# A change to a kernel

A Trainium2 kernel in raw Bass. Each change is traced through the code before it is run; then its result is given, and at the end why.

## The inputs

From the reference program:

~~~python
kernel_name = 'mk_adaln_ffn_d2_seqx_r8_380e8b'
~~~

The reference program's inputs, by name, type and shape:

~~~text
x: float32 [128, 32, 512]
cond_128: float32 [128, 128]
fside_S_0: float32 [32]
L0_cond_W0: float32 [128, 128]
L0_cond_b0: float32 [128]
L0_cond_W1: float32 [128, 128]
L0_cond_b1: float32 [128]
L0_cond_W2: float32 [128, 8]
L0_cond_b2: float32 [8]
L0_cond_weight: float32 [8, 32, 32, 1]
L0_cond_bias_k: float32 [8, 32]
L0_ffn_W_base: float32 [512, 512]
L0_ffn_b_base: float32 [512]
L0_ffn_lora_A: float32 [16, 8, 512]
L0_ffn_lora_B: float32 [16, 512, 8]
L0_ffn_router_W: float32 [16, 512]
L0_ffn_router_b: float32 [16]
L0_ffn_domain_prior: float32 [16]
L0_ffn_active: int32 [4]
L1_cond_weight: float32 [32, 8, 9]
L1_cond_c_weight: float32 [32, 128]
L1_ffn_base_W: float32 [512, 512]
L1_ffn_gate_W: float32 [28, 512]
L1_ffn_lora_A: float32 [28, 8, 512]
L1_ffn_lora_B: float32 [28, 512, 8]
~~~

## The kernel

This version passes the check below. Parts that the changes do not touch are left out, as marked.

~~~python
import numpy as np
import concourse.bass as bass
from concourse import mybir
from contextlib import ExitStack
P = 128
BATCH, CH, D = 128, 32, 512
BT = P // CH
NT = BATCH // BT
HC = D // P
NPH, NQ = 4, D // 4
GROUPS, GC, TAPS = 4, 8, 9
CG = BT * GROUPS
WIN = 12
KIM = WIN * GC
KC = KIM + BT
NQP = NQ + 2
E0, ACT0, R = 16, 4, 8
L0N = ACT0 * R
ZS = R + 1
Z0N = ACT0 * ZS
E1 = 28
L1N = E1 * R
H1N = L1N + E1
HB = L1N // 2
K1 = HB
K0 = 3 * L0N + 5
MK = 8
UA = 3
PHASED_OUT = True
SCALING = 2.0
EPS = 1e-12
UNROLL, LAG = 4, 2
C_COND, C_W0, C_W1, C_W2, C_B2, C_B0, C_B1, C_FS, C_CW = 0, 128, 256, 384, 392, 400, 401, 402, 434
C_END = C_CW + CH
class Tile:
    def __init__(self, i, c):
        self.i, self.c = i, c
    def __add__(self, n):
        return Tile(self.i, self.c + n)
    def n(self):
        return self.c if self.i is None else self.i * UNROLL + self.c
    def mod(self, m):
        return self.c % m
    def over(self, m):
        return self.c // m if self.i is None else self.i * (UNROLL // m) + self.c // m
    def count(self, of=1, part=1):
        return self.c * of + part if self.i is None else self.i * (UNROLL * of) + (self.c * of + part)
    def live(self):
        return self.i is not None or 0 <= self.c < NT
def steps(engine, step, first, last, loop_from, loops):
    for c in range(first, loop_from):
        step(Tile(None, c))
    with engine.Fori(0, loops) as i:
        for u in range(UNROLL):
            step(Tile(i, loop_from + u))
    for c in range(loop_from + loops * UNROLL, last + 1):
        step(Tile(None, c))
def build(nc, x, xt, pack, kw, rows_a, rows_b, router, active, b_base, w0, w1, a1, b1, wc, out):
    f32, f32r, i32, u32 = mybir.dt.float32, mybir.dt.float32r, mybir.dt.int32, mybir.dt.uint32
    ALU = mybir.AluOpType
    ACT = mybir.ActivationFunctionType
    X = mybir.AxisListType.X
    ctx = ExitStack()
    with ctx:
        def sb(name, shape, dt=f32):
            return ctx.enter_context(nc.sbuf_tensor(name, shape, dt))
        def pb(name, banks=1):
            return ctx.enter_context(nc.psum_tensor(name, [P, banks * 512], f32))
        def sem(name):
            return ctx.enter_context(nc.semaphore(name))
        scratch = nc.dram_tensor("x1_scratch", (NT, P, NPH, NQP), f32, kind="Internal").ap()
# ... lines 72 to 74 left out
        b1_sb = sb("b1_sb", [K1, 2, D])
# ... lines 76 to 89 left out
        b1_hi = sb("b1_hi", [K1, 2, D], f32r)
        b1_lo = sb("b1_lo", [K1, 2, D], f32r)
# ... lines 92 to 95 left out
        ones = sb("ones", [P, P])
        ones_r = sb("ones_r", [P, P], f32r)
        a0 = sb("a0", [P, HC, Z0N])
        minus_lo_row = sb("minus_lo_row", [P, 1])
        iota_e_i = sb("iota_e_i", [P, E1], i32)
        iota_e = sb("iota_e", [P, E1])
        m1 = sb("m1", [P, BATCH])
        m2 = sb("m2", [P, BATCH])
        am = sb("am", [P, MK])
        am_max = sb("am_max", [P, 1])
        am_exp = sb("am_exp", [P, MK])
        am_sum = sb("am_sum", [P, 1])
        am_rec = sb("am_rec", [P, 1])
        att = sb("att", [P, MK])
        att_t = sb("att_t", [P, BATCH])
        beta0 = sb("beta0", [P, NT])
        beta1 = sb("beta1", [P, CH])
        beta1_rows = sb("beta1_rows", [KC, NT, CH])
        beta5 = sb("beta5", [P, NT, 5])
        rs0 = sb("rs0", [P, Z0N])
        prior = sb("prior", [1, E0])
        prior_log = sb("prior_log", [1, E0])
        vall = sb("vall", [1, E0])
        vact = sb("vact", [1, ACT0])
        vrow = sb("vrow", [P, ACT0])
        z_add = sb("z_add", [P, NT, Z0N])
        x_sb = sb("x_sb", [P, 4, D])
        xt_sb = sb("xt_sb", [P, 4, HC * P])
        xt_hi = sb("xt_hi", [P, 2, HC * P], f32r)
        xt_lo = sb("xt_lo", [P, 2, HC * P], f32r)
        u_hi = sb("u_hi", [P, 4, Z0N + D], f32r)
        u_lo = sb("u_lo", [P, 4, Z0N + D], f32r)
        mix_hi = sb("mix_hi", [P, 4, P], f32r)
        mix_lo = sb("mix_lo", [P, 4, P], f32r)
        z0 = sb("z0", [P, Z0N])
        z0_nmax = sb("z0_nmax", [P, 1])
        z0_exp = sb("z0_exp", [P, ACT0])
        z0_sum = sb("z0_sum", [P, 1])
# ... lines 134 to 143 left out
        logits = sb("logits", [P, E1])
# ... lines 145 to 159 left out
        p_u, p_y0, p_chy, p_t = pb("p_u", 2), pb("p_y0", 2), pb("p_chy", 3), pb("p_t")
# ... lines 161 to 164 left out
        NY = D // 2
        ZA, ZB, ZE = 512 - Z0N - NY, 512, 512 + NY
        HALVES = {"a": (slice(ZA, ZB), slice(0, Z0N + NY)), "b": (slice(ZB, ZE), slice(Z0N + NY, Z0N + D))}
        p_z0 = p_y0[:, ZA:ZA + Z0N]
# ... lines 169 to 185 left out
        beta1_mm, beta1_done, beta0_mm, beta0_done = sem("beta1_mm"), sem("beta1_done"), sem("beta0_mm"), sem("beta0_done")
        beta1_moved, wc_beta_done = sem("beta1_moved"), sem("wc_beta_done")
        mix_mm, mix_act_done, mix_dve_done = sem("mix_mm"), sem("mix_act_done"), sem("mix_dve_done")
        raw_act_done, mix_rest_done = sem("raw_act_done"), sem("mix_rest_done")
# ... lines 190 to 196 left out
        b1_hi_done, b1_lo_done = sem("b1_hi_done"), sem("b1_lo_done")
        zrow_mm, rs0_done, vlog_done, vall_done = sem("zrow_mm"), sem("rs0_done"), sem("vlog_done"), sem("vall_done")
        vrow_done, z_mul_done, z_add_done = sem("vrow_done"), sem("z_mul_done"), sem("z_add_done")
        beta5_ones, beta5_hi, beta5_lo, beta5_done = sem("beta5_ones"), sem("beta5_hi"), sem("beta5_lo"), sem("beta5_done")
# ... lines 201 to 206 left out
        z0_mm, z0_done, z0_nmax_done, z0_exp_done = sem("z0_mm"), sem("z0_done"), sem("z0_nmax_done"), sem("z0_exp_done")
        z0_rec_done, alpha_done, g0_done, g0_hi_done = sem("z0_rec_done"), sem("alpha_done"), sem("g0_done"), sem("g0_hi_done")
        g0_lo_done, g0_beta_done = sem("g0_lo_done"), sem("g0_beta_done")
# ... lines 210 to 220 left out
        def is_last(tile):
            return tile.i is None and tile.c == NT - 1
        def at(tile, c):
            return tile.i is None and tile.c == c
        def y1_bank(tile):
            return p_u[:, 0:512] if is_last(tile) else p_y1
        def after(eng, semaphore, tile, ahead=0, of=1, part=1):
            t = tile + ahead
            if t.live():
                eng.wait_ge(semaphore, t.count(of, part))
        def after_dma(eng, semaphores, tile, ahead=0, count=16):
            t = tile + ahead
            if t.live():
                m = len(semaphores)
                eng.wait_ge(semaphores[t.mod(m)], (t.over(m) + 1) * count)
        p_mlp, p_vrow = p_y0[:, 512:512 + P], p_y0[:, 680:680 + ACT0]
        p_am, p_att, p_beta0 = p_t[:, 0:MK], p_t[0:MK, P:2 * P], p_t[:, 2 * P:2 * P + NT]
        p_beta1 = p_cv[:, 0:CH]
        p_rs0, p_rsw0 = p_cv[:, 0:Z0N], {"a": p_cv[:, Z0N:Z0N + NY], "b": p_t[:, 0:NY]}
        def by_phases(a):
            return a[:].rearrange("p (a r o) -> p a r o", r=NPH, o=GC)
        def by_group(a):
            return a.rearrange("p r (a o) -> p a r o", o=GC)
        def mix_blocks(tiles, n, b):
            rows = slice(b * CH, (b + 1) * CH)
            return (mix[rows, tiles, b * CH + n:(b + 1) * CH:BT],
                    p_mix[n * CH:(n + 1) * CH, :].rearrange("p (m t b) -> p t b m", b=BT, t=NT)[:, tiles, b])
        RAW = CH // BT * BATCH // 2
        def raw_blocks(n, b):
            rows = slice(b * CH, (b + 1) * CH)
            return (mix[rows, REST, b * CH + n:(b + 1) * CH:BT],
                    mix_raw[n * CH:(n + 1) * CH, :].rearrange("p (m t b) -> p t b m", b=BT, t=NT)[:, REST, b])
        def by_slot(z):
            return z.rearrange("p (s n) -> p s n", n=ZS)
        FIRST, REST = slice(0, UNROLL), slice(UNROLL, NT)
        W0_ORDER = (0, 2, 1, 3)
        MIX_FIRST, MIX_REST = BT * BT // 2, BT * BT
        @block.sync
        def _(sp):
            def load_w0(c):
                sp.dma_start(w_sb[:, c, :], w0[:, c * D:(c + 1) * D]).then_inc(ld_w0[c], 16)
            def load_xt(t):
                sp.dma_start(xt_sb[:, t % 4, :], xt[t]).then_inc(xt_loaded[t % 4], 16)
# ... lines 264 to 284 left out
            load_xt(3)
            sp.wait_ge(ld_rows_b, 16 * ACT0)
            for n in range(1, 3):
                sp.dma_start(b0_raw[n * L0N:(n + 1) * L0N], b0_raw[0:L0N]).then_inc(copied_b, 16)
# ... lines 289 to 296 left out
            b1_v = b1.rearrange("p (a d) -> p a d", a=2)
            sp.dma_start(b1_sb[:], b1_v).then_inc(ld_b1, 16)
            def step(s):
                if (s + -1).live():
                    v = s + -1
                    after_dma(sp, x1_stored, v)
                    after(sp, cv_mm, v, -2)
                    for j in range(WIN // NPH):
                        rows = slice(j * NPH * GC, (j + 1) * NPH * GC)
                        sp.dma_start(win[rows, v.mod(2)], windows[v.n()][:, :, j:j + NQ]).then_inc(win_loaded[v.mod(2)], 16)
                if (s + 2).live():
                    after(sp, x1_done, s, -2)
                    sp.dma_start(x_sb[:, (s + 2).mod(4), :], x_v[(s + 2).n()]).then_inc(x_loaded[(s + 2).mod(4)], 16)
                if (s + 5).live():
                    t = s + 5
                    after(sp, xt_lo_done, t, -4)
                    sp.dma_start(xt_sb[:, t.mod(4), :], xt[t.n()]).then_inc(xt_loaded[t.mod(4)], 16)
                if (s + -3).live():
                    v = s + -3
                    after(sp, y_done, v)
                    sp.dma_start(out_v[v.n()], y_sb[:, v.mod(2), :]).then_inc(y_stored[v.mod(2)], 16)
                if s.live():
                    after(sp, x1_done, s)
                    sp.dma_start(scratch[s.n()], x1[:, s.mod(4)]).then_inc(x1_stored[s.mod(4)], 16)
            steps(sp, step, 0, NT + 2, 3, 6)
            for n in range(2):
                sp.wait_ge(y_stored[n], 16 * NT // 2)
        @block.gpsimd
        def _(pool):
# ... lines 326 to 343 left out
            def zero_mix(groups):
                for n in groups:
                    pool.memset(mix[:, n * UNROLL:(n + 1) * UNROLL, :], 0.0).then_inc(mix_zeroed, 1)
            zero_mix(range(0, 3))
            pool.wait_ge(ld_act, 16)
            experts = [pool.value_load(act_sb[0:1, k:k + 1], min_val=0, max_val=E0 - 1) for k in range(ACT0)]
            pool.wait_ge(ld_rows_a, 16)
            for k in range(ACT0):
                pool.tensor_copy(a0[:, :, k * ZS:(k + 1) * ZS], rows_sb[:, :, bass.ds(experts[k], 1), :].rearrange("p c e n -> p c (e n)")
                                 ).then_inc(a0_done, 1)
            pool.wait_ge(vlog_done, 1)
            pool.tensor_tensor(vall[:], prior_log[:], rt_sb[:, 0], ALU.add).then_inc(vall_done, 1)
            pool.wait_ge(vall_done, 1)
            for k in range(ACT0):
                pool.tensor_copy(vact[:, k:k + 1], vall[:, bass.ds(experts[k], 1)]).then_inc(vact_done, 1)
            zero_mix(range(3, NT // UNROLL))
            def step(s):
                if s.live():
                    if at(s, 0):
                        pool.wait_ge(beta5_done, 1)
                    after(pool, wc_beta_done, s, -1)
                    after(pool, g0_tr, s, -1)
                    pool.tensor_copy(g0s[:, 3 * L0N:K0], beta5[:, s.n(), :]).then_inc(g0_beta_done, 1)
                    if at(s, 1):
                        pool.wait_ge(raw_act_done, 2)
                        pool.wait_ge(mix_zeroed, NT // UNROLL)
                    if at(s, 1) or at(s, 2):
                        pool.wait_ge(g0_beta_done, s.c + 1)
                        for n in range(2 * s.c - 2, 2 * s.c):
                            for b in range(BT):
                                pool.tensor_copy(*raw_blocks(n, b)).then_inc(mix_rest_done, 1)
                                pool.wait_ge(mix_rest_done, n * BT + b + 1)
                if s.live():
                    if at(s, 0):
                        pool.wait_ge(beta1_moved, 16 * BT)
                    if at(s, 1) or at(s, 2):
                        pool.wait_ge(mix_rest_done, MIX_REST // 2 * s.c)
                    after(pool, g0_beta_done, s)
                    after(pool, cv_mm, s, -2)
                    pool.tensor_copy(wc_sb[KIM:KC, s.mod(2)].rearrange("b g (r o) -> b g r o", r=NPH),
                                     beta1_rows[KIM:KC, s.n(), :].rearrange("b (g o) -> b g o", g=GROUPS).unsqueeze(2)
                                     .to_broadcast([BT, GROUPS, NPH, GC])).then_inc(wc_beta_done, 1)
                if at(s, 1):
                    pool.wait_ge(b1_hi_done, 1)
                    pool.wait_ge(wc_beta_done, 2)
                    pool.tensor_tensor(b1_lo[:], b1_sb[:], b1_hi[:].bitcast(f32), ALU.subtract).then_inc(b1_lo_done, 1)
                    pool.wait_ge(b1_lo_done, 1)
            steps(pool, step, 0, NT + 1, 3, 6)
        @block.scalar
        def _(act):
            act.dma_start(rt_sb[:], router.rearrange("p (a e) -> p a e", a=2)).then_inc(ld_rt, 16)
            def xt_high(t):
                after_dma(act, xt_loaded, t)
                after(act, u_mm["a"], t, -2)
                after(act, u_mm["b"], t, -2)
                nc.scalar.copy(xt_hi[:, t.mod(2)], xt_sb[:, t.mod(4)]).then_inc(xt_hi_done, 1)
            def mix_high(t):
                if t.i is None and t.c in (0, UNROLL):
                    if t.c == 0:
                        act.wait_ge(mix_act_done, MIX_FIRST)
                        act.wait_ge(mix_dve_done, MIX_FIRST)
                    else:
                        act.wait_ge(mix_rest_done, MIX_REST)
                after(act, mixed_mm, t, -4)
                nc.scalar.copy(mix_hi[:, t.mod(4)], mix[:, t.n(), :]).then_inc(mixt_hi_done, 1)
            def u_high(t, half):
                banks, cols = HALVES[half]
                after(act, u_mm[half], t)
                after(act, mixed_mm, t, -4)
                nc.scalar.copy(u_hi[:, t.mod(4), cols], p_u[:, banks]).then_inc(u_hi_done[half], 1)
            def mix_copies(tiles, ns):
                for n in ns:
                    for b in range(BT):
                        nc.scalar.copy(*mix_blocks(tiles, n, b)).then_inc(mix_act_done, 1)
            def w0_high(c):
                act.wait_ge(ld_w0[c], 16)
                nc.scalar.copy(w0_hi[:, c, Z0N:Z0N + D], w_sb[:, c]).then_inc(w0_hi_act, 1)
            act.wait_ge(eps_done, 1)
            nc.scalar.activation(prior_log[:], prior[:], ACT.Ln).then_inc(vlog_done, 1)
# ... lines 423 to 431 left out
            xt_high(second)
            act.wait_ge(a0_done, ACT0)
            nc.scalar.copy(w0_hi[:, :, 0:Z0N], a0[:]).then_inc(a0_hi_done, 1)
            act.wait_ge(ident_done, 1)
            nc.scalar.copy(win[KIM:KC, 1].rearrange("k (b g) q -> k b (g q)", g=GROUPS),
                           ident[KIM:KC, KIM:KC].unsqueeze(2).to_broadcast([BT, BT, GROUPS * NQ])).then_inc(batch_rows_done, 1)
            u_high(first, "b")
            act.wait_ge(mix_zeroed, 1)
# ... lines 440 to 443 left out
            act.wait_ge(rsw0_mm, 1)
            nc.scalar.copy(b0_raw[3 * L0N:3 * L0N + 3, NY:D], p_rsw0["b"][3 * L0N:3 * L0N + 3]).then_inc(rsw0b_done, 1)
            xt_high(third)
            u_high(second, "b")
            act.wait_ge(rs0_done, 1)
            nc.scalar.copy(b0_raw[3 * L0N:3 * L0N + 3, 0:NY], p_rsw0["a"][3 * L0N:3 * L0N + 3]).then_inc(rsw0_done, 1)
            act.wait_ge(rsw0_done, 1)
            act.wait_ge(rsw0b_done, 1)
            act.wait_ge(ld_rows_b, 16 * ACT0)
            act.wait_ge(copied_b, 16 * 4)
            nc.scalar.copy(b0_round[:], b0_raw[:]).then_inc(b0_round_done, 1)
            mix_high(second)
            def step(s):
# ... lines 457 to 459 left out
                def c1_high(v):
                    after(act, c1_tr, v)
                    after(act, y1_mm, v, -2)
                    nc.scalar.copy(by_group(c1_hi[:, v.mod(2)]), by_phases(c1)).then_inc(c1_hi_done, 1)
                def z0_exponent(v):
                    after(act, z0_nmax_done, v)
                    nc.scalar.activation(z0_exp[:], by_slot(z0[:])[:, :, R], ACT.Exp, bias=z0_nmax[:],
                                         accum_out=z0_sum[:]).then_inc(z0_exp_done, 1)
                def g0t_copied(v):
                    after(act, g0_tr, v)
                    nc.scalar.copy(g0t[:], p_g0t).then_inc(g0t_done, 1)
                def t_exponent(v):
                    after(act, ntop_done, v)
                    nc.scalar.activation(t_exp[:], top[:, 0:2], ACT.Exp, bias=ntop[:],
                                         accum_out=t_sum[:]).then_inc(t_exp_done, 1)
                def w1_high(n):
                    half = slice(n * HC // 2, (n + 1) * HC // 2)
                    act.wait_ge(ld_w1, 16)
                    nc.scalar.copy(w1_hi[:, half], w_sb[:, half]).then_inc(w1_hi_done, 1)
                def raw_copied(n):
                    half = slice(n * RAW, (n + 1) * RAW)
                    nc.scalar.copy(mix_raw[:, half], p_mix[:, half]).then_inc(raw_act_done, 1)
# ... lines 482 to 505 left out
                elif at(s, 2):
                    u_high(s + 3, "b")
                    act.wait_ge(ld_b1, 16)
                    nc.scalar.copy(b1_hi[:], b1_sb[:]).then_inc(b1_hi_done, 1)
                    c1_high(s + -LAG)
                    u_high(s + 3, "a")
# ... lines 512 to 514 left out
                    g0t_copied(s)
                    act.wait_ge(mix_zeroed, NT // UNROLL)
                    mix_high(s + 2)
                else:
# ... lines 519 to 541 left out
        def _(dve):
            V = nc.vector
            V.memset(ones[:], 1.0).then_inc(ones_done, 1)
            dve.wait_ge(ones_done, 1)
            V.tensor_copy(ones_r[:], ones[:]).then_inc(ones_r_done, 1)
            V.memset(beta5[:, :, 3:5], 1.0).then_inc(beta5_ones, 1)
            dve.wait_ge(ld_rt, 16)
            V.tensor_scalar(prior[:], rt_sb[:, 1], EPS, None, ALU.add).then_inc(eps_done, 1)
            dve.wait_ge(ident_done, 1)
            V.tensor_copy(ident_r[:], ident[:]).then_inc(ident_r_done, 1)
            dve.wait_ge(iotas_done, 1)
            V.tensor_copy(iota_e[:], iota_e_i[:]).then_inc(iota_e_done, 1)
            V.tensor_copy(win[KIM:KC, 0].rearrange("k (b g) q -> k b (g q)", g=GROUPS),
                          ident[KIM:KC, KIM:KC].unsqueeze(2).to_broadcast([BT, BT, GROUPS * NQ])).then_inc(batch_rows_0, 1)
            def xt_low(t):
                after(dve, xt_hi_done, t)
                V.tensor_tensor(xt_lo[:, t.mod(2)], xt_sb[:, t.mod(4)], xt_hi[:, t.mod(2)].bitcast(f32),
                                ALU.subtract).then_inc(xt_lo_done, 1)
            first, second, third = (Tile(None, t) for t in range(3))
            def mix_low(t, wait=None):
                after(dve, mixt_hi_done, t)
                if wait is not None:
                    wait()
                V.tensor_tensor(mix_lo[:, t.mod(4)], mix[:, t.n(), :], mix_hi[:, t.mod(4)].bitcast(f32),
                                ALU.subtract).then_inc(mixt_lo_done, 1)
            def w0_high(c, n):
                dve.wait_ge(ld_w0[c], 16)
                V.tensor_copy(w0_hi[:, c, Z0N:Z0N + D], w_sb[:, c]).then_inc(w0_hi_dve, 1)
                dve.wait_ge(w0_hi_dve, n)
            def w0_low(c):
                V.tensor_tensor(w0_lo[:, c, Z0N:Z0N + D], w_sb[:, c], w0_hi[:, c, Z0N:Z0N + D].bitcast(f32),
                                ALU.subtract).then_inc(w0_lo_done, 1)
            def u_low(t, half):
                banks, cols = HALVES[half]
                after(dve, u_hi_done[half], t)
                V.tensor_tensor(u_lo[:, t.mod(4), cols], p_u[:, banks], u_hi[:, t.mod(4), cols].bitcast(f32),
                                ALU.subtract).then_inc(u_lo_done[half], 1)
            def mix_copies(tiles, ns):
                for n in ns:
                    for b in range(BT):
                        V.tensor_copy(*mix_blocks(tiles, n, b)).then_inc(mix_dve_done, 1)
            def w1_low(n):
                half = slice(n * HC // 2, (n + 1) * HC // 2)
                dve.wait_ge(w1_hi_done, n + 1)
                V.tensor_tensor(w1_lo[:, half], w_sb[:, half], w1_hi[:, half].bitcast(f32),
                                ALU.subtract).then_inc(w1_lo_done, 1)
            def z_rows(tiles, n):
                count = tiles.stop - tiles.start
                V.tensor_tensor(z_add[:, tiles], rs0[:].unsqueeze(1).to_broadcast([P, count, Z0N]),
                                beta0[:, tiles].unsqueeze(2).to_broadcast([P, count, Z0N]), ALU.mult).then_inc(z_mul_done, 1)
                dve.wait_ge(z_mul_done, n)
                logits = z_add[:, tiles].rearrange("p t (s n) -> p t s n", n=ZS)[:, :, :, R]
                V.tensor_tensor(logits, logits, vrow[:].unsqueeze(1).to_broadcast([P, count, ACT0]),
                                ALU.add).then_inc(z_add_done, 1)
            after_dma(dve, xt_loaded, first)
            V.tensor_copy(xt_hi[:, 0], xt_sb[:, 0]).then_inc(xt_hi_done, 1)
            dve.wait_ge(ld_pack, 16)
            w0_high(0, 1)
            w0_low(0)
            dve.wait_ge(am_mm, 1)
            V.tensor_tensor(am[:], p_am, pack_sb[:, C_B2:C_B2 + MK], ALU.add).then_inc(am_done, 1)
            dve.wait_ge(am_done, 1)
            V.tensor_reduce(am_max[:], am[:], X, ALU.max, negate=True).then_inc(am_max_done, 1)
            w0_high(2, 2)
            w0_low(2)
            xt_low(first)
            dve.wait_ge(beta1_mm, 1)
            V.tensor_tensor(beta1[:], p_beta1, pack_sb[:, C_FS:C_FS + CH], ALU.add).then_inc(beta1_done, 1)
            dve.wait_ge(am_exp_done, 1)
            V.reciprocal(am_rec[:], am_sum[:]).then_inc(am_rec_done, 1)
            dve.wait_ge(am_rec_done, 1)
            V.tensor_scalar(att[:], am_exp[:], am_rec[:], None, ALU.mult).then_inc(att_done, 1)
            dve.wait_ge(w0_hi_act, 1)
            w0_low(1)
            dve.wait_ge(att_t_mm, 1)
            dve.wait_ge(att_t_zeroed, 1)
            V.tensor_copy(att_t[0:MK], p_att).then_inc(att_t_done, 1)
            dve.wait_ge(w0_hi_act, 2)
            w0_low(3)
            dve.wait_ge(beta0_mm, 1)
            V.tensor_copy(beta0[:], p_beta0).then_inc(beta0_done, 1)
            dve.wait_ge(a0_hi_done, 1)
            V.tensor_tensor(w0_lo[:, :, 0:Z0N], a0[:], w0_hi[:, :, 0:Z0N].bitcast(f32), ALU.subtract).then_inc(a0_lo_done, 1)
            xt_low(second)
            u_low(first, "b")
            dve.wait_ge(mix_zeroed, 1)
            dve.wait_ge(mix_mm, 1)
            mix_copies(FIRST, range(BT // 2, BT))
            u_low(first, "a")
            mix_low(first)
            dve.wait_ge(vrow_mm, 1)
            V.tensor_copy(vrow[:], p_vrow).then_inc(vrow_done, 1)
            dve.wait_ge(zrow_mm, 1)
            V.tensor_copy(rs0[:], p_rs0).then_inc(rs0_done, 1)
            dve.wait_ge(rs0_done, 1)
            dve.wait_ge(vrow_done, 1)
            z_rows(FIRST, 1)
            dve.wait_ge(beta0_done, 1)
            V.tensor_copy(beta5[:, :, 0].bitcast(f32r), beta0[:]).then_inc(beta5_hi, 1)
            dve.wait_ge(beta5_hi, 1)
            V.tensor_tensor(beta5[:, :, 1], beta0[:], beta5[:, :, 0], ALU.subtract).then_inc(beta5_lo, 1)
            dve.wait_ge(beta5_lo, 1)
            dve.wait_ge(beta5_ones, 1)
            V.tensor_copy(beta5[:, :, 2], beta5[:, :, 0]).then_inc(beta5_done, 1)
            u_low(second, "b")
            def step(s):
                def output(v):
                    after(dve, y1_mm, v)
                    after_dma(dve, y_stored, v, -2)
                    V.tensor_tensor(y_sb[:, v.mod(2), :].rearrange("p (f q) -> p f q", f=NPH),
                                    y1_bank(v).rearrange("p (f q) -> p f q", f=NPH), x1[:, v.mod(4), :, 1:1 + NQ],
                                    ALU.add).then_inc(y_done, 1)
                def residual(v):
                    after(dve, y0_mm, v)
                    after_dma(dve, x_loaded, v)
                    after_dma(dve, x1_stored, v, -4)
                    V.tensor_tensor(x1[:, v.mod(4), :, 1:1 + NQ], p_x1.rearrange("p (f q) -> p f q", q=NQ),
                                    x_sb[:, v.mod(4), :].rearrange("p (f q) -> p f q", f=NPH), ALU.add).then_inc(x1_done, 1)
                def c1_transposed(v):
                    after(dve, cv_mm, v)
                    after(dve, c1_hi_done, v, -1)
                    after(dve, c1_lo_done, v, -1)
                    V.transpose(c1[:], p_cv).then_inc(c1_tr, 1)
                def c1_low(v):
                    after(dve, c1_hi_done, v)
                    V.tensor_tensor(by_group(c1_lo[:, v.mod(2)]), by_phases(c1),
                                    by_group(c1_hi[:, v.mod(2)].bitcast(f32)), ALU.subtract).then_inc(c1_lo_done, 1)
                def g1t_low(v):
                    after(dve, g1t_hi_done, v)
                    V.tensor_tensor(g1t_lo[:], p_g1t, g1t_hi[:].bitcast(f32), ALU.subtract).then_inc(g1t_lo_done, 1)
                def z0_logits(v):
                    after(dve, z0_mm, v)
                    if at(v, 0):
                        dve.wait_ge(z_add_done, 1)
                    V.tensor_tensor(z0[:], p_z0, z_add[:, v.n(), :], ALU.add).then_inc(z0_done, 1)
                    after(dve, z0_done, v)
                    V.tensor_reduce(z0_nmax[:], by_slot(z0[:])[:, :, R], X, ALU.max, negate=True).then_inc(z0_nmax_done, 1)
                def g0_scaled(v):
                    after(dve, z0_exp_done, v)
                    V.reciprocal(z0_rec[:], z0_sum[:]).then_inc(z0_rec_done, 1)
                    after(dve, z0_rec_done, v)
                    V.tensor_scalar(alpha[:], z0_exp[:], z0_rec[:], SCALING, ALU.mult, ALU.mult).then_inc(alpha_done, 1)
                    after(dve, alpha_done, v)
                    V.tensor_tensor(g0[:].rearrange("p (s r) -> p s r", r=R), by_slot(z0[:])[:, :, 0:R],
                                    alpha[:].unsqueeze(2).to_broadcast([P, ACT0, R]), ALU.mult).then_inc(g0_done, 1)
                    after(dve, g0_done, v)
                    after(dve, g0_tr, v, -1)
                    V.tensor_copy(g0s[:, 0:3 * L0N].rearrange("p (a n) -> p a n", n=L0N)[:, 0:3:2, :],
                                  g0[:].unsqueeze(1).to_broadcast([P, 2, L0N])).then_inc(g0_hi_done, 1)
                    after(dve, g0_hi_done, v)
                    V.tensor_tensor(g0s[:, L0N:2 * L0N], g0[:], g0s[:, 0:L0N].bitcast(f32), ALU.subtract).then_inc(g0_lo_done, 1)
                ahead = at(s, NT - 2) or is_last(s)
                early = at(s, 0) or at(s, 1)
                if at(s, 0):
# ... lines 696 to 701 left out
                    V.scalar_tensor_tensor(b0_stack[:], b0_round[:].bitcast(f32), minus_lo_row[0:K0], b0_raw[:],
                                           ALU.mult, ALU.add).then_inc(b0_done, 1)
                    mix_low(s + 1)
                    u_low(s + 2, "b")
# ... lines 706 to 709 left out
                elif at(s, 1):
# ... lines 711 to 713 left out
                    u_low(s + 2, "a")
                    mix_low(s + 1)
                    u_low(s + 3, "b")
                    xt_low(s + 4)
                    dve.wait_ge(a1_hi_done, 1)
                    V.tensor_tensor(a1_lo[:], a1_sb[:], a1_hi[:].bitcast(f32), ALU.subtract).then_inc(a1_lo_done, 1)
                    u_low(s + 3, "a")
                    w1_low(0)
                elif at(s, 2):
                    u_low(s + 3, "b")
                    residual(s + -1)
                    c1_transposed(s + -LAG)
                    w1_low(1)
                    c1_low(s + -LAG)
                    z0_logits(s)
                    u_low(s + 3, "a")
                    g0_scaled(s)
                    mix_low(s + 1)
                else:
                    if (s + -LAG).live() and not is_last(s + -LAG):
                        c1_transposed(s + -LAG)
                    if (s + -3).live() and not is_last(s + -LAG):
                        g1t_low(s + -3)
                    if s.live() and not is_last(s):
                        z0_logits(s)
                    if (s + -LAG).live() and not is_last(s + -LAG):
# ... lines 740 to 750 left out
                if (s + -LAG).live():
# ... lines 752 to 754 left out
                    after(dve, h1_mm, v)
                    V.tensor_copy(logits[:], p_h1[:, L1N:H1N]).then_inc(logits_done, 1)
                    if not at(s, 2) and (s + 2).live():
                        mix_low(s + 2, lambda: after(dve, logits_done, v))
                    else:
                        after(dve, logits_done, v)
                    V.max(top[:], logits[:]).then_inc(top_done, 1)
                    after(dve, top_done, v)
                    V.tensor_scalar(ntop[:], top[:, 0:1], -1.0, None, ALU.mult).then_inc(ntop_done, 1)
                    V.max_index(top_i[:], top[:], logits[:]).then_inc(top_i_done, 1)
                    after(dve, top_i_done, v)
                    V.tensor_copy(top_f[:], top_i[:, 0:2]).then_inc(top_f_done, 1)
# ... lines 767 to 772 left out
                    after(dve, t_rec_done, v)
                    V.tensor_scalar(prob[:], t_exp[:], t_rec[:], SCALING, ALU.mult, ALU.mult).then_inc(prob_done, 1)
                    after(dve, prob_done, v)
                    after(dve, top_f_done, v)
                    V.tensor_scalar(gate_a[:], iota_e[:], top_f[:, 0:1], prob[:, 0:1], ALU.is_equal, ALU.mult).then_inc(gate_a_done, 1)
                    V.tensor_scalar(gate_b[:], iota_e[:], top_f[:, 1:2], prob[:, 1:2], ALU.is_equal, ALU.mult).then_inc(gate_b_done, 1)
                    after(dve, gate_a_done, v)
                    after(dve, gate_b_done, v)
                    V.tensor_tensor(gate[:], gate_a[:], gate_b[:], ALU.add).then_inc(gate_done, 1)
                    after(dve, gate_done, v)
                    after(dve, g1_tr, v, -1)
                    V.tensor_tensor(g1[:].rearrange("p a (e r) -> p a e r", r=R),
                                    p_h1[:, 0:L1N].rearrange("p (a e r) -> p a e r", a=2, r=R),
                                    gate[:].rearrange("p (a e) -> p a e", a=2).unsqueeze(3).to_broadcast([P, 2, E1 // 2, R]),
                                    ALU.mult).then_inc(g1_done, 1)
                    if is_last(v + 1):
                        c1_low(v + 1)
                if is_last(s + -LAG):
                    output(s + -3)
                if at(s, NT - 2):
                    z0_logits(s + 1)
                    g0_scaled(s + 1)
                if not early and not at(s, 2) and (s + UA).live():
                    u_low(s + UA, "b")
                    u_low(s + UA, "a")
                if not early and not ahead and s.live():
                    residual(s)
                if at(s, 2):
                    xt_low(s + 4)
                    mix_low(s + 2)
                    z_rows(REST, 2)
                    dve.wait_ge(z_add_done, 2)
            dve.wait_ge(x1_padded, 2)
            steps(dve, step, 0, NT + 2, 3, 6)
        @block.tensor
        def _(pe):
            mm = nc.tensor.matmul
            def hi_passes(psum, operands, start):
                for n, (lhs_hi, _, rhs_hi, rhs_lo) in enumerate(operands):
                    mm(psum, lhs_hi, rhs_hi, start=start and n == 0, stop=False)
                    mm(psum, lhs_hi, rhs_lo, start=False, stop=False)
            def lo_passes(psum, operands, stop):
                for n, (_, lhs_lo, rhs_hi, _) in enumerate(operands):
                    last = mm(psum, lhs_lo, rhs_hi, start=False, stop=stop and n == len(operands) - 1)
                return last
            def column_sums(psum, rows, hi, lo):
                for c in range(HC):
                    mm(psum, ones_r[:, 0:rows], hi[:, c], start=c == 0, stop=False)
                    last = mm(psum, ones_r[:, 0:rows], lo[:, c], start=False, stop=c == HC - 1)
                return last
            def u_operands(t, cols):
                slot = t.mod(2)
                return [(xt_hi[:, slot, c * P:(c + 1) * P], xt_lo[:, slot, c * P:(c + 1) * P], w0_hi[:, c, cols], w0_lo[:, c, cols])
                        for c in range(HC)]
            def u_half(t, half):
                banks, cols = HALVES[half]
                after(pe, xt_hi_done, t)
                after(pe, u_lo_done[half], t, -1)
                hi_passes(p_u[:, banks], u_operands(t, cols), True)
                after(pe, xt_lo_done, t)
                lo_passes(p_u[:, banks], u_operands(t, cols), True).then_inc(u_mm[half], 1)
            pe.wait_ge(ones_done, 1)
            def keep_busy(n):
                for _ in range(n):
                    mm(p_u[:, 0:P], ones[:], ones[:], start=True, stop=True)
            keep_busy(6)
            pe.wait_ge(ld_pack, 16)
            cond = pack_sb[:, C_COND:C_COND + BATCH]
            mm(p_mlp, pack_sb[:, C_W0:C_W0 + P], cond, start=True, stop=True).then_inc(u1_mm, 1)
            by_batch = [slice(b * CH, (b + 1) * CH) for b in range(BT)]
            mm(p_beta1, cond, pack_sb[:, C_CW:C_CW + CH], start=True, stop=True).then_inc(beta1_mm, 1)
            keep_busy(1)
            pe.wait_ge(m1_done, 1)
            mm(p_mlp, pack_sb[:, C_W1:C_W1 + P], m1[:], start=True, stop=True).then_inc(u2_mm, 1)
            keep_busy(2)
            pe.wait_ge(m2_done, 1)
            mm(p_am, m2[:], pack_sb[:, C_W2:C_W2 + MK], start=True, stop=True).then_inc(am_mm, 1)
            first = Tile(None, 0)
            banks, cols = HALVES["b"]
            def first_chunk(n):
                c = W0_ORDER[n]
                pe.wait_ge(w0_lo_done, n + 1)
                hi_passes(p_u[:, banks], u_operands(first, cols)[c:c + 1], n == 0)
            keep_busy(6)
            after(pe, xt_hi_done, first)
            first_chunk(0)
            keep_busy(4)
            first_chunk(1)
            keep_busy(3)
            pe.wait_ge(ident_done, 1)
            pe.wait_ge(att_done, 1)
            nc.tensor.transpose(p_att, att[:], ident[:]).then_inc(att_t_mm, 1)
            first_chunk(2)
            pe.wait_ge(ld_kw, 16)
            pe.wait_ge(att_t_done, 1)
            for b in range(BT):
                last = mm(p_beta0[by_batch[b]], kw_sb[0:MK, CH * CH:CH * CH + CH],
                          att_t[0:MK].rearrange("k (t b) -> k b t", b=BT)[:, b, :], start=True, stop=True)
            last.then_inc(beta0_mm, 1)
            for m in range(CH // BT):
                last = mm(p_mix[:, m * BATCH:(m + 1) * BATCH], kw_sb[:, m * BT * CH:(m + 1) * BT * CH], att_t[:],
# ... lines 874 to 876 left out
            after(pe, xt_lo_done, first)
            lo_passes(p_u[:, banks], u_operands(first, cols), True).then_inc(u_mm["b"], 1)
            pe.wait_ge(beta0_done, 1)
            pe.wait_ge(ones_r_done, 1)
            column_sums(p_rsw0["b"], P, w0_hi[:, :, cols], w0_lo[:, :, cols]).then_inc(rsw0_mm, 1)
            pe.wait_ge(a0_lo_done, 1)
            u_half(first, "a")
            pe.wait_ge(vact_done, ACT0)
            mm(p_vrow, ones[0:1, :], vact[:], start=True, stop=True).then_inc(vrow_mm, 1)
            pe.wait_ge(beta1_done, 1)
            _, cols = HALVES["a"]
            column_sums(p_cv[:, 0:Z0N + NY], P, w0_hi[:, :, cols], w0_lo[:, :, cols]).then_inc(zrow_mm, 1)
            u_half(Tile(None, 1), "b")
            def step(s):
                def mixing(v):
                    slot = v.mod(4)
                    if at(v, 0):
                        pe.wait_ge(vrow_done, 1)
                    after(pe, u_lo_done["a"], v)
                    after(pe, u_lo_done["b"], v)
# ... lines 897 to 903 left out
                def transpose_g0(v):
                    after(pe, g0_lo_done, v)
                    after(pe, g0_beta_done, v)
                    if at(v, 0):
                        pe.wait_ge(beta0_done, 1)
                        pe.wait_ge(ident_r_done, 1)
                    mm(p_g0t, g0s[:], ident_r[:], start=True, stop=True).then_inc(g0_tr, 1)
                def low_rank_0(v):
                    after(pe, g0t_done, v)
                    if at(v, 0):
                        pe.wait_ge(b0_done, 1)
                    mm(p_y0[:, ZA + Z0N:ZB], g0t[:], b0_stack[:, 0:NY], start=False, stop=True, skip_group_check=True)
                    mm(p_y0[:, ZB:ZE], g0t[:], b0_stack[:, NY:D], start=False, stop=True).then_inc(y0_mm, 1)
                def conv(v):
                    after_dma(pe, win_loaded, v, 0, 16 * (WIN // NPH))
                    after(pe, c1_tr, v, -1)
                    after(pe, wc_beta_done, v)
                    if at(v, 0):
                        pe.wait_ge(ld_wc, 32)
                        pe.wait_ge(batch_rows_done, 1)
                        pe.wait_ge(batch_rows_0, 1)
                        pe.wait_ge(rsw0_done, 1)
                    for g in range(GROUPS):
                        for j in range(P // CH):
                            rows = slice(j * CH, (j + 1) * CH)
                            last = mm(p_cv[rows, :].rearrange("p (b g m) -> p b g m", b=BT, g=GROUPS)[:, :, g], wc_sb[:, v.mod(2), g, :],
                                      win[:, v.mod(2)].rearrange("p (b g) q -> p b g q", g=GROUPS)[:, :, g, rows],
                                      start=True, stop=True)
                    last.then_inc(cv_mm, 1)
                def transpose_g1(v):
                    after(pe, g1_done, v)
                    after(pe, g1t_lo_done, v, -1)
                    if at(v, 0):
                        pe.wait_ge(rsw0b_done, 1)
                    for a in range(2):
                        last = nc.tensor.transpose(p_g1t[:, a, :], g1[:, a, :], ident[:])
                    last.then_inc(g1_tr, 1)
                def low_rank_1(v, between=lambda: None):
                    ranks = [(g1t_hi[:, a, :], g1t_lo[:, a, :], b1_hi[:, a, :], b1_lo[:, a, :]) for a in range(2)]
                    after(pe, g1t_hi_done, v)
                    hi_passes(y1_bank(v), ranks, False)
                    after(pe, g1t_lo_done, v)
                    between()
                    lo_passes(y1_bank(v), ranks, True).then_inc(y1_mm, 1)
                def lows_1(v):
                    lows = [(c1_hi[:, v.mod(2), c, :], c1_lo[:, v.mod(2), c, :], a1_hi[:, c, :], a1_lo[:, c, :]) for c in range(HC)]
                    after(pe, c1_hi_done, v)
                    after(pe, g1_done, v, -1)
                    if at(v, 0):
                        pe.wait_ge(a1_lo_done, 1)
                        pe.wait_ge(mix_act_done, MIX_FIRST)
                        pe.wait_ge(mix_dve_done, MIX_FIRST)
                        pe.wait_ge(raw_act_done, 2)
                    hi_passes(p_h1[:, 0:H1N], lows, True)
                    after(pe, c1_lo_done, v)
                    lo_passes(p_h1[:, 0:H1N], lows, True).then_inc(h1_mm, 1)
                def base_1(v, between=lambda: None):
                    full = [(c1_hi[:, v.mod(2), c, :], c1_lo[:, v.mod(2), c, :], w1_hi[:, c, :], w1_lo[:, c, :]) for c in range(HC)]
                    if at(v, 0):
                        pe.wait_ge(w1_lo_done, 2)
                    elif not is_last(v):
                        after(pe, y_done, v, -1)
                    hi_passes(y1_bank(v), full, True)
                    between()
                    lo_passes(y1_bank(v), full, False)
# ... lines 969 to 1031 left out
                    low_rank_1(s + -3)
                    lows_1(s + -LAG)
                    t = s + UA
                    if t.live():
                        u_half(t, "b")
                        transpose_g0(s)
                        u_half(t, "a")
                        low_rank_0(s)
                    base_1(s + -LAG)
                    conv(s + -1)
                    transpose_g1(s + -LAG)
                if at(s, 2):
                    pe.wait_ge(b1_lo_done, 1)
            steps(pe, step, 0, NT + 1, 3, 6)
def by_phase(a):
    return np.ascontiguousarray(a.reshape(*a.shape[:-1], NQ, NPH).swapaxes(-1, -2)).reshape(a.shape)
def lay_out(i):
    f = np.float32
    pack = np.zeros((P, C_END), f)
    pack[:, C_COND:C_COND + BATCH] = i["cond_128"].T
    pack[:, C_W0:C_W0 + P] = i["L0_cond_W0"]
    pack[:, C_W1:C_W1 + P] = i["L0_cond_W1"]
    pack[:, C_W2:C_W2 + MK] = i["L0_cond_W2"]
    pack[:, C_B2:C_B2 + MK] = i["L0_cond_b2"][None, :]
    pack[:, C_B0] = i["L0_cond_b0"]
# ... lines 1057 to 1083 left out
def kernel(**inputs):
    import concourse.bacc as bacc
    from concourse.bass_utils import run_bass_kernel_spmd
    arrays = lay_out({k: np.asarray(v) for k, v in inputs.items()})
    nc = bacc.Bacc("TRN2", target_bir_lowering=False, num_devices=1)
    args = {n: nc.dram_tensor(f"in_{n}", a.shape, mybir.dt.from_np(a.dtype), kind="ExternalInput").ap()
            for n, a in arrays.items()}
    out = nc.dram_tensor("out", (BATCH, CH, D), mybir.dt.float32, kind="ExternalOutput").ap()
    build(nc, out=out, **args)
    r = run_bass_kernel_spmd(nc, [{f"in_{n}": a for n, a in arrays.items()}], core_ids=[0])
    phased = r.results[0]["out"].reshape(BATCH, CH, NPH, NQ)
    return np.ascontiguousarray(phased.swapaxes(-1, -2)).reshape(BATCH, CH, D)
~~~

## The check

Each version is built for the chip and then run in the instruction-level simulator with its race detector on. The run must end, and the outputs must be finite and agree with the reference within bounds. A version can fail by a data race, a semaphore race, a deadlock, NaN or inf, wrong values, a read of memory that it has not written, or a refusal by the build. The simulator fills memory that was never written with NaN and refuses most reads of bytes that still belong to an earlier tile.

## Change 1, to the kernel above

~~~diff
--- before.py
+++ after.py
@@ -108,7 +108,7 @@
         am_rec = sb("am_rec", [P, 1])
         att = sb("att", [P, MK])
         att_t = sb("att_t", [P, BATCH])
-        beta0 = sb("beta0", [P, NT])
+        beta0 = sb("beta0", [P, NT, 1])
         beta1 = sb("beta1", [P, CH])
         beta1_rows = sb("beta1_rows", [KC, NT, CH])
         beta5 = sb("beta5", [P, NT, 5])
@@ -118,7 +118,7 @@
         vall = sb("vall", [1, E0])
         vact = sb("vact", [1, ACT0])
         vrow = sb("vrow", [P, ACT0])
-        z_add = sb("z_add", [P, NT, Z0N])
+        z_add = sb("z_add", [P, 2, Z0N])
         x_sb = sb("x_sb", [P, 4, D])
         xt_sb = sb("xt_sb", [P, 4, HC * P])
         xt_hi = sb("xt_hi", [P, 2, HC * P], f32r)
@@ -357,6 +357,16 @@
             for k in range(ACT0):
                 pool.tensor_copy(vact[:, k:k + 1], vall[:, bass.ds(experts[k], 1)]).then_inc(vact_done, 1)
             zero_mix(range(3, NT // UNROLL))
+            def z_row(t):
+                after(pool, z0_done, t, -2)
+                pool.tensor_tensor(z_add[:, t.mod(2)], rs0[:], beta0[:, t.n(), :].to_broadcast([P, Z0N]), ALU.mult).then_inc(z_mul_done, 1)
+                after(pool, z_mul_done, t)
+                logits = z_add[:, t.mod(2)].rearrange("p (s n) -> p s n", n=ZS)[:, :, R]
+                pool.tensor_tensor(logits, logits, vrow[:], ALU.add).then_inc(z_add_done, 1)
+            pool.wait_ge(beta0_done, 1)
+            pool.wait_ge(rs0_done, 1)
+            pool.wait_ge(vrow_done, 1)
+            z_row(Tile(None, 0))
             def step(s):
                 if s.live():
                     if at(s, 0):
@@ -364,20 +374,20 @@
                     after(pool, wc_beta_done, s, -1)
                     after(pool, g0_tr, s, -1)
                     pool.tensor_copy(g0s[:, 3 * L0N:K0], beta5[:, s.n(), :]).then_inc(g0_beta_done, 1)
+                    if (s + 1).live():
+                        z_row(s + 1)
                     if at(s, 1):
                         pool.wait_ge(raw_act_done, 2)
                         pool.wait_ge(mix_zeroed, NT // UNROLL)
-                    if at(s, 1) or at(s, 2):
-                        pool.wait_ge(g0_beta_done, s.c + 1)
-                        for n in range(2 * s.c - 2, 2 * s.c):
+                        pool.wait_ge(g0_beta_done, 2)
+                        pool.wait_ge(z_add_done, 3)
+                        for n in range(BT):
                             for b in range(BT):
                                 pool.tensor_copy(*raw_blocks(n, b)).then_inc(mix_rest_done, 1)
                                 pool.wait_ge(mix_rest_done, n * BT + b + 1)
                 if s.live():
                     if at(s, 0):
                         pool.wait_ge(beta1_moved, 16 * BT)
-                    if at(s, 1) or at(s, 2):
-                        pool.wait_ge(mix_rest_done, MIX_REST // 2 * s.c)
                     after(pool, g0_beta_done, s)
                     after(pool, cv_mm, s, -2)
                     pool.tensor_copy(wc_sb[KIM:KC, s.mod(2)].rearrange("b g (r o) -> b g r o", r=NPH),
@@ -386,8 +396,10 @@
                 if at(s, 1):
                     pool.wait_ge(b1_hi_done, 1)
                     pool.wait_ge(wc_beta_done, 2)
-                    pool.tensor_tensor(b1_lo[:], b1_sb[:], b1_hi[:].bitcast(f32), ALU.subtract).then_inc(b1_lo_done, 1)
-                    pool.wait_ge(b1_lo_done, 1)
+                    for n in range(BT):
+                        a, cols = n // 2, slice(n % 2 * NY, (n % 2 + 1) * NY)
+                        pool.tensor_tensor(b1_lo[:, a, cols], b1_sb[:, a, cols], b1_hi[:, a, cols].bitcast(f32), ALU.subtract).then_inc(b1_lo_done, 1)
+                        pool.wait_ge(b1_lo_done, n + 1)
             steps(pool, step, 0, NT + 1, 3, 6)
         @block.scalar
         def _(act):
@@ -585,14 +597,6 @@
                 dve.wait_ge(w1_hi_done, n + 1)
                 V.tensor_tensor(w1_lo[:, half], w_sb[:, half], w1_hi[:, half].bitcast(f32),
                                 ALU.subtract).then_inc(w1_lo_done, 1)
-            def z_rows(tiles, n):
-                count = tiles.stop - tiles.start
-                V.tensor_tensor(z_add[:, tiles], rs0[:].unsqueeze(1).to_broadcast([P, count, Z0N]),
-                                beta0[:, tiles].unsqueeze(2).to_broadcast([P, count, Z0N]), ALU.mult).then_inc(z_mul_done, 1)
-                dve.wait_ge(z_mul_done, n)
-                logits = z_add[:, tiles].rearrange("p t (s n) -> p t s n", n=ZS)[:, :, :, R]
-                V.tensor_tensor(logits, logits, vrow[:].unsqueeze(1).to_broadcast([P, count, ACT0]),
-                                ALU.add).then_inc(z_add_done, 1)
             after_dma(dve, xt_loaded, first)
             V.tensor_copy(xt_hi[:, 0], xt_sb[:, 0]).then_inc(xt_hi_done, 1)
             dve.wait_ge(ld_pack, 16)
@@ -619,7 +623,7 @@
             dve.wait_ge(w0_hi_act, 2)
             w0_low(3)
             dve.wait_ge(beta0_mm, 1)
-            V.tensor_copy(beta0[:], p_beta0).then_inc(beta0_done, 1)
+            V.tensor_copy(beta0[:, :, 0], p_beta0).then_inc(beta0_done, 1)
             dve.wait_ge(a0_hi_done, 1)
             V.tensor_tensor(w0_lo[:, :, 0:Z0N], a0[:], w0_hi[:, :, 0:Z0N].bitcast(f32), ALU.subtract).then_inc(a0_lo_done, 1)
             xt_low(second)
@@ -633,13 +637,10 @@
             V.tensor_copy(vrow[:], p_vrow).then_inc(vrow_done, 1)
             dve.wait_ge(zrow_mm, 1)
             V.tensor_copy(rs0[:], p_rs0).then_inc(rs0_done, 1)
-            dve.wait_ge(rs0_done, 1)
-            dve.wait_ge(vrow_done, 1)
-            z_rows(FIRST, 1)
             dve.wait_ge(beta0_done, 1)
-            V.tensor_copy(beta5[:, :, 0].bitcast(f32r), beta0[:]).then_inc(beta5_hi, 1)
+            V.tensor_copy(beta5[:, :, 0].bitcast(f32r), beta0[:, :, 0]).then_inc(beta5_hi, 1)
             dve.wait_ge(beta5_hi, 1)
-            V.tensor_tensor(beta5[:, :, 1], beta0[:], beta5[:, :, 0], ALU.subtract).then_inc(beta5_lo, 1)
+            V.tensor_tensor(beta5[:, :, 1], beta0[:, :, 0], beta5[:, :, 0], ALU.subtract).then_inc(beta5_lo, 1)
             dve.wait_ge(beta5_lo, 1)
             dve.wait_ge(beta5_ones, 1)
             V.tensor_copy(beta5[:, :, 2], beta5[:, :, 0]).then_inc(beta5_done, 1)
@@ -671,9 +672,8 @@
                     V.tensor_tensor(g1t_lo[:], p_g1t, g1t_hi[:].bitcast(f32), ALU.subtract).then_inc(g1t_lo_done, 1)
                 def z0_logits(v):
                     after(dve, z0_mm, v)
-                    if at(v, 0):
-                        dve.wait_ge(z_add_done, 1)
-                    V.tensor_tensor(z0[:], p_z0, z_add[:, v.n(), :], ALU.add).then_inc(z0_done, 1)
+                    after(dve, z_add_done, v)
+                    V.tensor_tensor(z0[:], p_z0, z_add[:, v.mod(2), :], ALU.add).then_inc(z0_done, 1)
                     after(dve, z0_done, v)
                     V.tensor_reduce(z0_nmax[:], by_slot(z0[:])[:, :, R], X, ALU.max, negate=True).then_inc(z0_nmax_done, 1)
                 def g0_scaled(v):
@@ -723,8 +723,8 @@
                     u_low(s + 3, "b")
                     residual(s + -1)
                     c1_transposed(s + -LAG)
+                    c1_low(s + -LAG)
                     w1_low(1)
-                    c1_low(s + -LAG)
                     z0_logits(s)
                     u_low(s + 3, "a")
                     g0_scaled(s)
@@ -800,8 +800,6 @@
                 if at(s, 2):
                     xt_low(s + 4)
                     mix_low(s + 2)
-                    z_rows(REST, 2)
-                    dve.wait_ge(z_add_done, 2)
             dve.wait_ge(x1_padded, 2)
             steps(dve, step, 0, NT + 2, 3, 6)
         @block.tensor
@@ -832,19 +830,13 @@
                 after(pe, xt_lo_done, t)
                 lo_passes(p_u[:, banks], u_operands(t, cols), True).then_inc(u_mm[half], 1)
             pe.wait_ge(ones_done, 1)
-            def keep_busy(n):
-                for _ in range(n):
-                    mm(p_u[:, 0:P], ones[:], ones[:], start=True, stop=True)
-            keep_busy(6)
             pe.wait_ge(ld_pack, 16)
             cond = pack_sb[:, C_COND:C_COND + BATCH]
             mm(p_mlp, pack_sb[:, C_W0:C_W0 + P], cond, start=True, stop=True).then_inc(u1_mm, 1)
             by_batch = [slice(b * CH, (b + 1) * CH) for b in range(BT)]
             mm(p_beta1, cond, pack_sb[:, C_CW:C_CW + CH], start=True, stop=True).then_inc(beta1_mm, 1)
-            keep_busy(1)
             pe.wait_ge(m1_done, 1)
             mm(p_mlp, pack_sb[:, C_W1:C_W1 + P], m1[:], start=True, stop=True).then_inc(u2_mm, 1)
-            keep_busy(2)
             pe.wait_ge(m2_done, 1)
             mm(p_am, m2[:], pack_sb[:, C_W2:C_W2 + MK], start=True, stop=True).then_inc(am_mm, 1)
             first = Tile(None, 0)
@@ -853,12 +845,9 @@
                 c = W0_ORDER[n]
                 pe.wait_ge(w0_lo_done, n + 1)
                 hi_passes(p_u[:, banks], u_operands(first, cols)[c:c + 1], n == 0)
-            keep_busy(6)
             after(pe, xt_hi_done, first)
             first_chunk(0)
-            keep_busy(4)
             first_chunk(1)
-            keep_busy(3)
             pe.wait_ge(ident_done, 1)
             pe.wait_ge(att_done, 1)
             nc.tensor.transpose(p_att, att[:], ident[:]).then_inc(att_t_mm, 1)
@@ -1041,7 +1030,7 @@
                     conv(s + -1)
                     transpose_g1(s + -LAG)
                 if at(s, 2):
-                    pe.wait_ge(b1_lo_done, 1)
+                    pe.wait_ge(b1_lo_done, BT)
             steps(pe, step, 0, NT + 1, 3, 6)
 def by_phase(a):
     return np.ascontiguousarray(a.reshape(*a.shape[:-1], NQ, NPH).swapaxes(-1, -2)).reshape(a.shape)
~~~

### Trace

1. The diff, hunk by hunk.
- `beta0` becomes `[P, NT, 1]`; same bytes.
- `z_add` shrinks from NT slots to 2.
- Pool gains `z_row(t)`: reads `rs0`, `beta0`, `vrow`; writes `z_add[:, t.mod(2)]`; waits `z0_done`, `z_mul_done`; prologue waits `beta0_done`, `rs0_done`, `vrow_done`, then `z_row(0)`.
- Pool step: `z_row(s + 1)` after the `g0s` copy; all 16 `raw_blocks` copies move to step 1, behind `g0_beta_done >= 2`, `z_add_done >= 3`.
- Pool: the `mix_rest_done` wait before the `wc_sb` copy is removed.
- Pool: the `b1_lo` subtract is split in 4; `b1_lo_done` reaches 4.
- DVE: `z_rows` removed; `beta0[:, :, 0]` in three places; waits on `rs0_done`, `vrow_done` removed.
- DVE `z0_logits`: waits `z_add_done` per tile, reads slot `v.mod(2)`.
- DVE step 2: `c1_low` before `w1_low(1)`; `z_rows(REST, 2)` and its wait removed.
- PE: all `keep_busy` matmuls into `p_u[:, 0:P]` removed; final wait becomes `b1_lo_done >= BT`.

2. Constants: BT = 4, NT = 32, ZS = 9, Z0N = 36, NY = 256, MIX_REST = 16. `steps(pool, step, 0, 33, 3, 6)` runs static 0..2, loop 3..26, static 27..33. `z_row` runs for t = 0, then t = s+1 up to 31 (step 31 skips it: tile 32 is not live). Both `z_mul_done` and `z_add_done` reach t+1 after row t, 32 at the end.

3. Does the `z_add` ring overwrite a slot still being read? `after(pool, z0_done, t, -2)` waits `z0_done >= t-1`, raised by DVE's `V.tensor_tensor(z0[:], p_z0, z_add[:, v.mod(2), :]...)` for tile t-2, the last reader of that slot. t = 0, 1: not live, fresh slots. t = 2: `z0_done >= 1`. Loop trip i = 2, u = 1: t = Tile(2, 5) = 13, slot 5 % 2 = 1, wait Tile(2, 3).count = 12, which is tile 11, slot 1. t = 31: wait 30. The reader waits `after(dve, z_add_done, v)` = v+1, and that add follows `after(pool, z_mul_done, t)`. The ring is closed in both directions.

4. Operands of `z_row`. `rs0`, `beta0`, `vrow`, `z_add` are SBUF, legal for GpSimd; the three prologue waits follow their DVE writers. `beta0[:, t.n(), :]` is `[P, 1]` with a loop-valued index, the form pool already gives `beta5[:, s.n(), :]`, broadcast to `[P, 36]`. `logits` is `[P, 4]` with step 9, matching `vrow` `[P, ACT0]`. Values equal the old `z_rows`.

5. Can different increments meet a wait on the new pool semaphores? The Trainium skill, "GPSIMD Engine Reference", says consecutive Pool instructions are no barrier between cores, so order must come from waits. Mul t+1 is issued after mul t is awaited, so `z_mul_done` is ordered. Add t+1 against add t: in step s, `after(pool, g0_tr, s, -1)` covers `transpose_g0(s-1)`, after `g0_lo_done(s-1)`, after `z0_logits(s-1)`, after `z_add_done >= s`, i.e. add s-1. Add s may be unawaited when `z_row(s+1)` starts. Between the two adds stand `after(pool, z_mul_done, t)` and other awaited Pool instructions; the same page has each core start instruction N+1 after finishing its share of N, so an awaited later mul implies the earlier add has been served by every core. The two adds touch different slots. The wait `z_add_done >= s+1` is then met only by add s; a stricter detector reading leaves a small chance of a semaphore race.

6. Deadlock around step 1 of pool. Order: `g0s` copy(1), `z_row(2)` needing `z0_done >= 1`, already implied by `g0_tr >= 1` just awaited. `z_add_done >= 3` is its own row 2. `raw_act_done >= 2` was awaited here before. The 16 copies need nothing external; `n * BT + b + 1` runs 1..16, equal to MIX_REST, awaited by `mix_high(4)` on ACT. They now finish earlier in pool order than before, which adds no cycle. The removed wait `mix_rest_done >= MIX_REST // 2 * s.c` is covered by the last in-loop wait at 16.

7. Deadlock in the steady state. In step s, `z_row(s+1)` waits `z0_done >= s`, implied by `g0_tr >= s`, so pool gains no new external wait. DVE's `z0_logits(v)` now needs pool to reach step v-1's `z_row`: `g0_tr(v-2)` and all of pool step v-2, including `cv_mm(v-4)`. The existing edge: PE `transpose_g0(v-1)` waits `g0_beta_done(v-1)`, issued just before `z_row(v)`; and `z0_mm(v)` comes from `mixing`. In DVE order `z0_logits(v)` follows `g0_scaled(v-1)` (single `z0` buffer), so `g0_tr(v-2)` needs only earlier DVE work. `cv_mm(v-4)` comes from `conv(s + -1)` in PE step v-3, needing `wc_beta_done(v-4)` from pool step v-4 and DVE step v-3 at most. No cycle.

8. The early tiles. `z0_logits(2)` needs pool step 1's `z_row(2)`: `wc_beta_done >= 1`, `g0_tr >= 1`; fine. `z0_logits(3)` needs pool to leave step 1, where `pool.wait_ge(b1_hi_done, 1)` waits for ACT step 2: `u_high(5, "b")` first, needing `u_mm["b"]` of tile 5 and `mixed_mm` of tile 1. PE's `u_half(5, "b")` needs `u_lo_done["b"]` of tile 4 (DVE step 1) and `xt_low(5)` (DVE step 1). Before the change, `transpose_g0(2)` already needed pool past this wait, so PE issues that `u_half` ahead of `transpose_g0(2)`. DVE step 3 comes later than everything it needs. At the tail, `z0_logits(31)` in DVE step 30 needs pool step 30: `g0_tr(29)`, `cv_mm(27)`, both earlier. The early PE and ACT orders in `step` and `mixing` are left out.

9. `b1_lo` split. `NY = D // 2` is defined at `build` level. n = 0..3 gives (a, cols) = (0, 0:256), (0, 256:512), (1, 0:256), (1, 256:512): all of `[K1, 2, D]`. Each is awaited; PE waits for 4 at step 2, before `low_rank_1(0)` in step 3.

10. Removed DVE waits on `rs0_done`, `vrow_done`. They guarded `z_rows` reads; DVE reads neither buffer now. PSUM sources stay guarded: ACT waits `rs0_done` before reading `p_rsw0["a"]`, `conv(0)` waits `rsw0_done`, `mixing(0)` waits `vrow_done`. `dve.wait_ge(beta0_done, 1)` still precedes the `beta5` copies.

11. `c1_low(0)` moved up. It waits `c1_hi_done(0)`, from ACT's `c1_high` in step 2 after `c1_tr`. `w1_low(1)` now follows, needing `w1_hi_done >= 2`; `c1_high(0)` waits only on `c1_tr` and ACT's earlier lines. PE's `u_half(5, "b")` needs no DVE step-2 work ahead of `c1_low`. `base_1(0)` still waits `w1_lo_done >= 2`.

12. `keep_busy` removal. It wrote `p_u[:, 0:128]` in bank 0 with `start=True`. Half "a" uses columns 220:512, started by its own `start=True`; half "b" uses bank 1, started at `first_chunk(0)`. The last tile's `y1_bank` is `p_u[:, 0:512]`, first written whole by `base_1` with `start=True`. No read depended on the dummies, and they carried no waits; `pe.wait_ge(ones_done, 1)` stays for `p_vrow`.

13. Weighing. No certain fault appears. The riskiest new access is the reuse of `z_add` slots, closed by `after(pool, z0_done, t, -2)` and `after(dve, z_add_done, v)`. Remaining risks: the ordering of `z_add_done` increments, a cycle through unprinted early steps, and the broadcast of a loop-indexed operand. The version should pass.

Verdict before the run: it passes the check (chance of passing: 70 in 100).

### Result

The version failed with a data race.

~~~text
RaceCondition: Serialization hazard (Pool instruction with Q7 core 6 reading SBUF partitions 96-111 then Pool instruction with Q7 core 0 reading SBUF partitions 96-111): the earlier instruction is Pool instruction #38 and engine Pool is only synchronized with Pool instructions through #37 when the current instruction issues; two Q7 cores both reading, or both writing, the same 16 SBUF partitions at the same time can corrupt data and hang the Pool engine (seen on trn2 hardware). Make the Pool engine wait for the earlier instruction's completion before it issues the current one.
Earlier instruction:
I-547 :  PL TensorTensor wait:S[z_mul_done]>=2 out=[dt.float32@z_add_set+44:[[72, 128], [9, 4]]] in=[dt.float32@z_add_set+44:[[72, 128], [9, 4]], dt.float32@vrow_set:[[4, 128], [1, 4]]] op=AluOpType.add  update:S[z_add_done]++1
Current instruction:
I-550 :  PL TensorCopy wait:S[g0_beta_done]>=1 out=[dt.float32@wc_sb_set+24576:[[256, 4], [1, 128]]] in=[dt.float32@beta1_rows_set+98304:[[1024, 4], [8, 4], [0, 4], [1, 8]]]  update:S[wc_beta_done]++1
~~~

## Trying a fix

The earlier instruction is the add of `z_row(1)`: offset 44 is slot 1 (36) plus `R` (8), on 128 partitions, where core 6 serves 96-111. The current one is step 0's `wc_sb` copy. Its operands start at `KIM` = 96, so core 0 serves them. The added `z_row(s + 1)` sets this off: its wait, `z_mul_done >= 2`, precedes the add (#38), and the copy's `g0_beta_done >= 1` answers for an instruction before the row. Only step 1 waits for its add, with `z_add_done >= 3`; step 0 and steps 2 to 30 leave the same gap. The repair must make Pool await each add before operands start at partition 96. A wait ending `z_row` covers every row, the prologue's included; one before the `wc_sb` copy would also close this hazard.

~~~diff
--- before.py
+++ after.py
@@ -364,4 +364,5 @@
                 logits = z_add[:, t.mod(2)].rearrange("p (s n) -> p s n", n=ZS)[:, :, R]
                 pool.tensor_tensor(logits, logits, vrow[:], ALU.add).then_inc(z_add_done, 1)
+                after(pool, z_add_done, t)
             pool.wait_ge(beta0_done, 1)
             pool.wait_ge(rs0_done, 1)
~~~

Row t raises `z_add_done` to t+1, and the new wait asks for exactly that, so Pool cannot reach a `wc_sb` copy with an add pending. It waits only on Pool's own just-issued add, which adds no outside dependency and orders the increments. Step 31 issues no row, and row 31 is awaited in step 30. The remaining risk is a second fault hidden by this early stop, in the moved DVE lines or unprinted steps. Chance of passing: 86 in 100.

The patched version passed the check.

The run confirms that awaiting each `z_row` add closes the reported hazard; the patched version was not run on a chip. The patch cures the fault and keeps the change. In the steps only waits lie between the row and the next Pool instruction; the prologue also awaits row 0, whose next instruction covers the same partitions. The `z_add_done >= 3` wait in step 1 is now redundant. A wait before the `wc_sb` copy would also serve.

## Why change 1 failed

The rule comes from the message: two Q7 cores must not both read, or both write, the same 16 partitions at once. In a Pool compute instruction the cores are counted from the operand's start partition.

In the kernel before the change, `after(pool, g0_beta_done, s)` awaited the `g0s` copy, which in step 0 stood directly ahead of the `wc_sb` copy; in steps 1 and 2 the `raw_blocks` copies in between were awaited too. The message reports corruption and hangs on trn2; no chip run is shown.

The trace in hindsight. Step 5 came closest and stopped short. It noted "Add s may be unawaited when `z_row(s+1)` starts", then compared adds only with adds: "The two adds touch different slots." It passed over what lies between as "other awaited Pool instructions" and never named the add's successor. Its argument went by slots and by each core's share of an instruction, and did not ask whether that share names the same partitions in the next one.

The printed code hinted otherwise. The copy starts at `KIM` = 96 on four partitions. Its guard `after(pool, g0_beta_done, s)` protects no data shared with the `g0s` copy; it awaited the previous Pool instruction, which `z_row` displaced. The change itself adds `pool.wait_ge(z_add_done, 3)` before the `raw_blocks` copies, in step 1 only; step 6 weighed it only for deadlock, as "its own row 2". Step 13 then named the reuse of `z_add` slots as the riskiest new access; those slots are closed.

The counts in steps 2, 3, 9 and 12 recount correctly. The doubt in steps 5 and 13 about `z_add_done` ordering does not apply to the patched version, where each add is awaited.

To carry over. When an instruction is inserted into a GpSimd stream, compare the start partitions of its operands with those of the Pool instructions around it. Where different cores would both read, or both write, the same 16 partitions, the later instruction must be issued only after a wait or an explicit drain that covers the earlier one's completion. Disjoint tensors do not clear such a pair.
